# Scaled context product with residual, then capacity-limited top-two mixture-of-experts feed-forward

A Trainium2 kernel in raw Bass, and a series of changes to it. Each change is traced through the code, then its result is given.

Each engine runs its own instruction stream, and named semaphores order the streams against each other. In the first phase PE multiplies scaled rows by the context in four batches, the result rows in `x_all` are stored by SP, and `router` computes expert logits for sixteen tiles of 128 rows in three groups. DVE picks two experts per row, PE counts each row's place within a capacity of 640, and Pool scatters row notes into `lists`. In the second phase eight experts run in turn: PE multiplies gathered rows by fp16 high and low halves of `w1`, with tiles alternating between the two banks of `mm1[0]`, ACT and DVE build the hidden values and split `w2`, and DVE combines the products into `acc` for Pool to scatter back. Meanwhile SP reloads `w1_stage` and `w2_stage` for the next expert, and DVE takes the peaks that set its scales.

## The inputs

The reference program's inputs, by name, type and shape:

~~~text
x: float32 [4, 512, 512]
ctx_2048: float32 [4, 512, 512]
g_xattn: float32 [1]
g_ffn: float32 [1]
L0_ffn_Wg: float32 [512, 8]
L0_ffn_w1: float32 [8, 512, 2048]
L0_ffn_w2: float32 [8, 2048, 512]
~~~

## The kernel

This version passes the check below. Parts that the changes do not touch are left out, as marked.

~~~python
from contextlib import ExitStack
import concourse.bass as bass
from concourse import mybir
F32 = mybir.dt.float32
F16 = mybir.dt.float16
BF16 = mybir.dt.bfloat16
I32 = mybir.dt.int32
ALU = mybir.AluOpType
ACT = mybir.ActivationFunctionType
X = mybir.AxisListType.X
P = 128
B, T, D = 4, 512, 512
E, F = 8, 2048
S = B * T
C = 640
MT = T // P
NT = S // P
KD = D // P
NF = F // P
NS = C // P
WIDE = 512
FULL = WIDE // P
REST = C - WIDE
PART = 32
PARTS = REST // PART
ORDER = [0, 1, FULL, 2, 3]
EPS = 1e-5
FP8_MAX = 448.0
ACT_EPS, W_EPS = 1e-4, 1e-6
EXPONENT = 0x7F800000
HALF_BIAS = 0x1FC00000
SNAP = 2.0 ** 20 * (1.0 + 2.0 ** -6)
SNAP_MIN = 1.5 * 2.0 ** 14 * (1.0 + 2.0 ** -6)
JC = KD * MT
GROUPS = ((0, 8), (8, 12), (12, 16))
W1_TILES = (0, 1, 3, 7)
NORMS = ((0, 4), (4, 8), (8, 12), (12, 15), (15, 16))
FIRST_KEPT = 6
W_TOP = 32.0
NORM_TOP = 1024.0
W_LEAST = 2.0 ** -100
NORM_LEAST = 2.0 ** -60
GATE_SCALE = 2.0 ** 14
SKIP = 4096.0
FREE_NOTES = 4
COPIES = 16
def need(eng, sem, value):
    if not isinstance(value, int) or value > 0:
        eng.wait_ge(sem, value)
def alone(eng, sem):
    eng.sem_inc(sem, 1)
class Chain:
    def __init__(self, eng, sem, base, steps):
        self.eng, self.sem, self.base, self.steps, self.n = eng, sem, base, steps, 0
    def step(self, ins):
        ins.then_inc(self.sem, 1)
        self.n += 1
        self.eng.wait_ge(self.sem, self.base + self.n)
    def end(self):
        assert self.n == self.steps, (self.n, self.steps)
def build(nc, x, ctx_in, g_xattn, g_ffn, wg, w1, w2, out, xsplit, lists):
    with ExitStack() as stack:
        def sb(name, shape, dt):
            return stack.enter_context(nc.sbuf_tensor(name, shape, dt))
        def ps(name, shape, dt):
            return stack.enter_context(nc.psum_tensor(name, shape, dt))
        def sem(name):
            return stack.enter_context(nc.semaphore(name))
# ... lines 69 to 81 left out
        KB = 256
        region = sb("region", [P, 102 * KB], F32)
        def cut(start_kib, kib, dt=F32):
            piece = region[:, start_kib * KB:(start_kib + kib) * KB]
            return piece if dt == F32 else piece.bitcast(dt)
# ... lines 87 to 111 left out
        def room(start_kib, kib, dt=F32):
            piece = rooms[:, start_kib * KB:(start_kib + kib) * KB]
            return piece if dt == F32 else piece.bitcast(dt)
# ... lines 115 to 149 left out
        first_code = sb("first_code", [P, E], F32)
        marks = sb("marks", [P, NT, 1], F16)
        notes = sb("notes", [P, 2, NT, 2], F32)
        goals = sb("goals", [P, 2, NT], I32)
        code_of = sb("code_of", [P, 2, NT], F32)
        unused = sb("unused", [P, 2, NT], F32)
        zeros = sb("zeros", [P, 2 * E * C // P], F32)
        here_gates = sb("here_gates", [P, 2, NT, E], F32)
        entries = sb("entries", [P, NS, 2], F32)
        slot_now = sb("slot_now", [P, NT], F32)
        found = sb("found", [P, NS, 3], F32)
        empty = sb("empty", [P, NS], F32)
        row_next = sb("row_next", [P, NS], I32)
        back_next = sb("back_next", [P, NS], I32)
        back_now = sb("back_now", [P, NS], I32)
        unscale_now = sb("unscale_now", [P, 2], F32)
        gate_now = sb("gate_now", [P, NS], F32)
        gate_rest = sb("gate_rest", [P, 2], F32)
        is_small = sb("is_small", [P, E], F32)
        top1 = sb("top1", [P, NF], F32)
        top2 = sb("top2", [P, KD], F32)
        peak = sb("peak", [P, 2], F32)
        spare = sb("spare", [P, 2], F32)
        peak_all = sb("peak_all", [P, 2], F32)
        unit = sb("unit", [P, 2], F32)
        w_scale = sb("w_scale", [P, 2], F32)
        w_unscale = sb("w_unscale", [P, 2], F32)
        above = cut(40, 4).rearrange("p (i e f) -> p i e f", i=NT, e=E)
        equal = cut(44, 4).rearrange("p (i e f) -> p i e f", i=NT, e=E)
        mm1 = [ps(f"mm1_{i}", [P, 2, 512], F32) for i in range(2)]
        mm2 = [ps(f"mm2_{i}", [P, D], F32) for i in range(2)]
        marks_ps = ps("marks_ps", [P, 512], F32)
        xT_ps = ps("xT_ps", [P, 2 * KD, P], F16)
        def products(f):
            return mm1[0][:, f % 2, :]
# ... lines 185 to 198 left out
        def group_of(i):
            return [i0 <= i < i1 for i0, i1 in GROUPS].index(True)
        def norm_of(i):
            return [i0 <= i < i1 for i0, i1 in NORMS].index(True)
        def logits_of(g):
            return late_logit_ps if g == 2 else logit_ps
        def xqT_of(b):
            return xqT[b % 2].rearrange("p (m k t) -> p m k t", m=MT, k=KD)
# ... lines 207 to 215 left out
        late_logit_ps = mm1[0][:, 1, 0:NT * E].rearrange("p (i e) -> p i e", i=NT)
        def first_onehot(i):
            if i < FIRST_KEPT:
                return cut(32, 8, F16)[:, i * C:(i + 1) * C]
            return cut(48, 16, F16)[:, (i - FIRST_KEPT) * C:(i - FIRST_KEPT + 1) * C]
# ... lines 221 to 245 left out
        FIND_STEPS, SCALE_STEPS, NOW_STEPS = 1, 3, 5
        WF = NF // KD
        block = stack.enter_context(nc.Block())
        @block.sync
        def _(sp):
# ... lines 251 to 253 left out
            def first_w1():
                for k in range(KD):
                    sp.dma_start(w1_stage[:, k, :], w1_t[0, :, k, :]).then_inc(w1_in[k], 16)
# ... lines 257 to 265 left out
            def store_rows(b):
                sp.wait_ge(q["prod_read"], (b + 1) * MT)
                sp.dma_start(out_t[b], x_all[:, b * MT:(b + 1) * MT, :]).then_inc(q["rows_out"], 16)
            first_w1()
            sp.wait_ge(q["prod_done"], 2 * MT)
# ... lines 271 to 275 left out
            def turn_slots(n):
                sp.wait_ge(q["mm1_done"], n * NF)
                alone(sp, q["sp_passed"])
                for s in range(NS):
                    if s == FULL:
                        sp.wait_ge(q["rest_first"], n)
                        alone(sp, q["sp_passed"])
                        sp.wait_ge(q["rest_more"], n * (PARTS - 1))
                        alone(sp, q["sp_passed"])
                    sp.wait_ge(x_got[s], 16 * n + 16)
                    alone(sp, q["sp_passed"])
                    sp.dma_start_transpose(xT[:, :, s * P:(s + 1) * P], x_slots[:, s, :]).then_inc(xT_in[s], 16)
            def load_w1_part(e, k, after):
                sp.wait_ge(q["w1_lo"], after * KD + k + 1)
                if W1_TILES[k] > 0:
                    alone(sp, q["sp_passed"])
                    sp.wait_ge(q["mm1_done"], after * NF + W1_TILES[k])
                alone(sp, q["sp_passed"])
                sp.dma_start(w1_stage[:, k, :], w1_t[e, :, k, :]).then_inc(w1_in[k], 16)
            def load_w2_part(e, k, after):
                sp.wait_ge(q["w2_lo"], after * NF + WF * (k + 1))
                alone(sp, q["sp_passed"])
                sp.dma_start(w2_stage[:, WF * k:WF * (k + 1), :],
                             w2_t[e, :, WF * k:WF * (k + 1), :]).then_inc(w2_in[k], 16)
            sp.wait_ge(x_got[FULL - 1], 16)
            alone(sp, q["sp_passed"])
            load_w1_part(1, 0, 0)
            sp.wait_ge(x_got[FULL], 16)
            sp.dma_start_transpose(xT[:, :, FULL * P:NS * P], x_slots[:, FULL, :]).then_inc(xT_in[FULL], 16)
            def weights(e):
                load_w1_part(e + 1, 1, e)
                load_w1_part(e + 1, 2, e)
                load_w2_part(e + 1, 0, e)
                load_w1_part(e + 1, 3, e)
                for k in range(1, KD):
                    load_w2_part(e + 1, k, e)
                turn_slots(e + 1)
            with nc.sync.Fori(0, E - 2) as e:
                weights(e)
                load_w1_part(e + 2, 0, e + 1)
            weights(E - 2)
        @block.gpsimd
        def _(pool):
            for t, v in ((eps4, 4.0 * EPS), (eps_row, 4.0 * D * D * EPS), (unit448, 1.0 / FP8_MAX), (ident32, 0.0), (ones32, 1.0), (ident16, 0.0),
                         (before, 0.0), (ones16, 1.0), (lower_e, 0.0), (spare, 0.0), (zeros, 0.0)):
                last = nc.gpsimd.memset(t[:], v)
            last.then_inc(q["const_base"], 1)
            pool.wait_ge(q["const_base"], 1)
            for t in (ident32, ident16):
                last = nc.gpsimd.affine_select(out=t[:, :], in_=t[:, :], compare_op=ALU.not_equal, fill=1.0, base=0,
# ... lines 326 to 338 left out
            nc.gpsimd.iota(marks[:, :, 0], [[P, NT]], base=1, channel_multiplier=1,
                           allow_small_or_imprecise_dtypes=True).then_inc(q["consts"], 1)
            pool.dma_start(wg_sb[:, :, :], wg_t).then_inc(q["consts_in"], 16)
            pool.dma_start(lists_flat, zeros[:, :]).then_inc(q["zeros_in"], 16)
            def by_blocks(b, scales):
                parts = ctx[b].rearrange("p (j n) -> p j n", n=P)
                return nc.gpsimd.tensor_tensor(parts, parts, scales.unsqueeze(2).broadcast_to([P, JC, P]), ALU.mult)
            def context_up(b):
                pool.wait_ge(q["c_up_ready"], b + 1)
                by_blocks(b, c_up[:, b, :]).then_inc(c_upped[b], 1)
            def context_down(b):
                pool.wait_ge(q["c_rounded"], b + 1)
                by_blocks(b, c_deq[:, b, :]).then_inc(c_ready[b], 1)
# ... lines 352 to 378 left out
            def weight_peak(j, n):
                pool.wait_ge(q[f"peak{j + 1}_in"], n)
                alone(pool, q["pool_passed"])
                nc.gpsimd.partition_all_reduce(peak_all[:, j:j + 1], peak[:, j:j + 1], P,
                                               bass.bass_isa.ReduceOp.max).then_inc(q[f"peak{j + 1}_out"], 1)
            def gather_x(n, first=False):
                pool.wait_ge(q["idx_ready"], n + 1)
                if not first:
                    for s in range(NS):
                        pool.wait_ge(xT_in[s], 16 * n)
                alone(pool, q["pool_passed"])
                for s in range(NS):
                    pool.indirect_dma_start(
                        x_slots[:, s, :], None, xsplit,
                        bass.IndirectOffsetOnAxis(ap=row_next[:, s:s + 1], axis=0)).then_inc(x_got[s], 16)
            def gather_acc():
                for s in range(NS):
                    pool.indirect_dma_start(
                        acc[:, s, :], None, out_rows,
                        bass.IndirectOffsetOnAxis(ap=row_next[:, s:s + 1], axis=0)).then_inc(acc_got[s], 16)
            def scatter(e, s):
                pool.wait_ge(q["combined"], e * NS + ORDER.index(s) + 2)
                alone(pool, q["pool_passed"])
                pool.indirect_dma_start(
                    out_rows, bass.IndirectOffsetOnAxis(ap=back_now[:, s:s + 1], axis=0), acc[:, s, :], None,
                    bounds_check=S - 1, oob_is_err=False).then_inc(rows_back[s], 16)
            def note_after(j):
                return (j - FREE_NOTES) * 4 // 7 + 1
            nc.gpsimd.partition_all_reduce(spare[:, 0:1], spare[:, 1:2], P, bass.bass_isa.ReduceOp.max)
            pool.wait_ge(q["split_out"], 32 * B)
            gather_x(0, first=True)
            pool.wait_ge(q["zeros_in"], 16)
            pool.wait_ge(q["notes_ready"], 1)
            pool.wait_ge(q["rows_out"], 16 * B)
            gather_acc()
            for i in range(NT):
                for w in range(2):
                    need(pool, q["mm1_done"], min(NF, note_after(2 * i + w)))
                    pool.indirect_dma_start(
                        lists, bass.IndirectOffsetOnAxis(ap=goals[:, w, i:i + 1], axis=0), notes[:, w, i, :], None,
                        bounds_check=E * C - 1, oob_is_err=False).then_inc(q["lists_out"], 16)
            pool.wait_ge(q["lists_out"], 16 * 2 * NT)
            pool.dma_start(entries[:, :, :], lists_t[0]).then_inc(q["entries_in"], 16)
            with nc.gpsimd.Fori(0, E - 1) as e:
                weight_peak(0, e + 1)
                pool.wait_ge(q["now_ready"], e * NOW_STEPS + 1)
# ... lines 425 to 428 left out
                for s in ORDER[1:]:
                    scatter(e, s)
                for s in range(NS):
                    pool.wait_ge(rows_back[s], 16 * e + 16)
                    alone(pool, q["pool_passed"])
# ... lines 434 to 439 left out
        def _(pe):
# ... lines 441 to 446 left out
            def spread_tops(b):
                pe.wait_ge(q["ctop_diag"], b + 1)
                pe.matmul(spread_ps, ones32[0:JC, :], c_most_diag, start=True, stop=True).then_inc(q["ctop_all"], 1)
            def turn_x(b, ms=range(MT)):
                for m in ms:
# ... lines 452 to 454 left out
                    for k in range(KD):
                        mm = pe.transpose(turn_xs[m % 2][:, k, :], xq[b % 2][:, (m * KD + k) * P:(m * KD + k + 1) * P],
                                          ident32[:, :])
                    mm.then_inc(q["xT_turned"], 1)
            def attend(b, ms=range(MT)):
                for m in ms:
                    i = b * MT + m
                    pe.wait_ge(q["xqT_ready"], i + 1)
                    pe.wait_ge(c_ready[b], 1)
                    need(pe, q["prod_read"], i - len(prod) + 1)
                    for k in range(KD):
                        mm = pe.matmul(prod[i % len(prod)], xqT_of(b)[:, m, k, :], ctx[b][:, k * T:(k + 1) * T],
                                       start=(k == 0), stop=(k == KD - 1))
                    mm.then_inc(q["prod_done"], 1)
            def turn_norm(b, ms=range(MT)):
                for m in ms:
                    i = b * MT + m
                    pe.wait_ge(q["xn_ready"], i + 1)
                    need(pe, q["xnT_ready"], i - 1)
                    for k in range(KD):
                        mm = pe.transpose(turn_ns[m % 2][:, k, :], xn[:, m, k * P:(k + 1) * P], ident32[:, :])
                    mm.then_inc(q["xnT_turned"], 1)
            def router(b, ms=range(MT)):
                for m in ms:
                    i = b * MT + m
                    g = group_of(i)
                    if g == 2:
                        pe.wait_ge(q["xqT_ready"], NT)
                    else:
                        pe.wait_ge(q["c_kept"], B)
                        need(pe, q["logits_read"], min(g, 2))
                    pe.wait_ge(q["xnT_ready"], i + 1)
                    if i == 0:
                        pe.wait_ge(q["consts_in"], 16)
                    bank = mm1[0][:, 1, :] if g >= 2 else spare_ps
                    for k in range(KD):
                        mm = pe.matmul(bank[:, i * E:(i + COPIES) * E], xnT[:, m, k, :],
                                       wg_sb[:, k, :].unsqueeze(1).broadcast_to([P, COPIES, E]),
                                       start=(k == 0), stop=(k == KD - 1), skip_group_check=True)
                    mm.then_inc(q["logits_done"], 1)
            def gram(j, k):
                pe.wait_ge((w1_in, w2_in)[j][k], 16)
                need(pe, q["sums_read"], j)
                data = (w1_stage[:, k, :], w2_stage[:, WF * k:WF * (k + 1), :].rearrange("p f d -> p (f d)"))[j]
                tops = data.bitcast(BF16).rearrange("p (c t) -> p c t", t=2)[:, :, 1]
                for c in range(NF):
                    piece = tops[:, c * P:(c + 1) * P]
                    mm = pe.matmul(gram_ps, piece, piece, start=(k == 0 and c == 0), stop=(k == KD - 1 and c == NF - 1),
                                   skip_group_check=True)
                mm.then_inc(q["grammed"], 1)
            def sums(j):
                pe.wait_ge(q["squared"], j + 1)
                pe.matmul(sums_ps, ones32[:, :], squares[:, j:j + 1], start=True, stop=True,
                          skip_group_check=True).then_inc(q["summed"], 1)
            def place(g):
                pe.wait_ge(q["chosen_ready"], g + 1)
                if g == 0:
                    pe.wait_ge(q["xqT_ready"], NT)
                else:
                    pe.wait_ge(q["place_read"], g)
                for j in range(*GROUPS[g]):
                    pe.matmul(place_ps[:, j, :], before[:, :], chosen16[:, j, :], start=(j == 0), stop=False,
                              skip_group_check=True)
                    mm = pe.matmul(place_ps[:, j + 1:NT + 1, :], ones16[:, :],
                                   chosen16[:, j:j + 1, :].broadcast_to([P, NT - j, E]), start=False,
                                   stop=(j == NT - 1), skip_group_check=True)
                mm.then_inc(q["placed"], 1)
            def find_rows(i0, i1):
                for i in range(i0, i1):
                    pe.wait_ge(q["onehot_ready"], i + 1)
                    if i == 0:
                        pe.wait_ge(q["sums_read"], 2)
                    for s in range(NS):
                        mm = pe.matmul(found_ps[:, s, 0:1], first_onehot(i)[:, s * P:(s + 1) * P], marks[:, i, 0:1],
                                       start=(i == 0 and s == 0), stop=(i == NT - 1), skip_group_check=True)
                    mm.then_inc(q["found_done"], 1)
            def turn_slots(s, into):
                pe.wait_ge(x_got[s], 16)
                if s >= 2:
                    pe.wait_ge(xT_in[s - 2], 16)
                for j in range(2 * KD):
                    mm = pe.transpose(into[:, j, :], x_slots[:, s, j * P:(j + 1) * P], ident16[:, :])
                mm.then_inc(q["turned_slots"], 1)
            turn_tops(0)
            spread_tops(0)
            turn_tops(1)
# ... lines 541 to 574 left out
            turn_norm(1, [0])
            router(0, [0, 1, 2])
            turn_norm(1, [1])
            turn_x(3, [1])
            router(0, [3])
            attend(3, [0])
            turn_norm(1, [2])
            router(1, [0])
            turn_norm(1, [3])
            router(1, [1, 2, 3])
            turn_x(3, [2])
            attend(3, [1, 2])
            turn_norm(2, [0])
            turn_x(3, [3])
            turn_norm(2, [1, 2])
            attend(3, [3])
            turn_norm(2, [3])
            router(2, [0, 1])
            place(0)
            sums(1)
            router(2, [2])
            turn_norm(3, [0])
            router(2, [3])
            turn_norm(3, [1])
            router(3, [0])
            turn_norm(3, [2])
            router(3, [1])
            place(1)
            turn_norm(3, [3])
            router(3, [2, 3])
            find_rows(0, 7)
            place(2)
# ... lines 607 to 611 left out
            PASSES = ((0, 0), (0, 1), (1, 0))
# ... lines 613 to 623 left out
            def first_rows():
                wide = F // PARTS
                for k in range(KD):
                    for wh, xh in PASSES:
                        for g in range(PARTS):
                            mm = pe.matmul(rest1_flat[PART * g:PART * (g + 1), :], xT[:, xh * KD + k, WIDE:WIDE + PART],
                                           w1_split[:, wh, k, wide * g:wide * (g + 1)],
                                           start=(k == 0 and wh + xh == 0), stop=(k == KD - 1 and wh == 1))
                return mm
# ... lines 633 to 637 left out
            def second(e, s, last, first=0, end=NF, extra=None):
                if first == 0:
                    pe.wait_ge(q["combined"], e * NS + (1 if s < 2 else ORDER.index(s - 2) + 2))
                for f in range(first, end):
                    if s == 0:
# ... lines 643 to 647 left out
                if end == NF:
                    mm.then_inc(q["mm2_done"], 1)
            def bump(name):
                pe.matmul(rest2[:, 0:E], ident16[:, :], ones16[:, 0:E], start=True, stop=True).then_inc(q[name], 1)
            def end_loop(name):
                pe.matmul(rest_idle, ident16[:, :], ones16[:, 0:E], start=True, stop=True).then_inc(q[name], 1)
            def no_rest(e, last):
                pe.wait_ge(q["rest2_read"], e + 1)
# ... lines 656 to 667 left out
            def small_rest(e, last):
# ... lines 669 to 673 left out
                for j in range(NF // PARTS):
                    for hh, wh in PASSES:
                        for g in range(PARTS):
                            f = g * (NF // PARTS) + j
                            mm = pe.matmul(rest2[PART * g:PART * (g + 1), :], hidden_rest[:, hh, f, 0, :],
                                           w2_split[:, wh, f, :], start=(j == 0 and hh + wh == 0),
                                           stop=(j == NF // PARTS - 1 and hh == 1))
                mm.then_inc(q["rest2_done"], 1)
            def large_rest(e, last):
                with nc.tensor.Fori(1, PARTS) as c:
# ... lines 684 to 694 left out
            def expert(e, last):
                for s in range(FULL):
                    pe.wait_ge(xT_in[s], 16 * e + 16)
                for f in range(NF):
                    pe.wait_ge(q["hidden_done"], e * NF + f + 1)
                    for k in range(KD):
                        for wh, xh in PASSES:
                            if f == 0 and wh + xh == 0:
                                pe.wait_ge(q["w1_hi"], e * KD + k + 1)
                            if f == 0 and wh == 1:
                                pe.wait_ge(q["w1_lo"], e * KD + k + 1)
                            mm = pe.matmul(products(f), w1_split[:, wh, k, f * P:(f + 1) * P], xT[:, xh * KD + k, 0:WIDE],
                                           start=(k == 0 and wh + xh == 0), stop=(k == KD - 1 and wh == 1))
                    mm.then_inc(q["mm1_done"], 1)
                    if f == 1:
                        load = pe.value_load(loads[0:1, bass.ds(e, 1)], min_val=0, max_val=S)
                second(e, 0, last)
                pe.wait_ge(xT_in[FULL], 16 * e + 16)
                with pe.If(load <= WIDE):
                    no_rest(e, last)
                with pe.Else():
                    some_rest(e, last)
                    with pe.If(load <= WIDE + PART):
                        small_rest(e, last)
                    with pe.Else():
                        large_rest(e, last)
                second(e, 2, last)
                second(e, 3, last)
# ... lines 723 to 727 left out
        def _(act):
            def x_tile(b, m):
                return x_all[:, b * MT + m, :]
# ... lines 731 to 754 left out
            def up(b, h):
                act.wait_ge(q["x_up_ready"], b + 1)
                by_parts(b, range(2 * h, 2 * h + 2), x_up).then_inc(x_upped[b], 1)
# ... lines 758 to 767 left out
            def context_up(b):
                act.wait_ge(q["c_up_ready"], b + 1)
                context_by_blocks(b, c_up).then_inc(c_upped[b], 1)
            def context_down(b):
                act.wait_ge(q["c_rounded"], b + 1)
                context_by_blocks(b, c_deq).then_inc(c_ready[b], 1)
# ... lines 774 to 809 left out
            def copy_norm(b, ms):
                for m in ms:
                    need(act, q["logits_done"], (b - 1) * MT + m + 1)
                    act.wait_ge(q["xnT_turned"], b * MT + m + 1)
                    nc.scalar.activation(xnT[:, m, :, :], turn_ns[m % 2], ACT.Copy).then_inc(q["xnT_ready"], 1)
            def halve(b, h):
                need(act, q["split_out"], 32 * b)
# ... lines 817 to 819 left out
            def keep_logits(g):
                tiles = slice(*GROUPS[g])
                act.wait_ge(q["logits_done"], GROUPS[g][1])
                nc.scalar.activation(logits[:, tiles, :], logits_of(g)[:, tiles, :], ACT.Copy).then_inc(q["logits_read"], 1)
            def exponents():
                act.wait_ge(q["exp_in"], 1)
                nc.scalar.activation(prob[:, :, :], prob[:, :, :], ACT.Exp).then_inc(q["exp_out"], 1)
            def first_columns(s):
                act.wait_ge(q["turned_slots"], s + 1)
                nc.scalar.activation(xT[:, :, s * P:(s + 1) * P], xT_banks[s % 2][:, :, :],
                                     ACT.Copy).then_inc(xT_in[s], 16)
            act.dma_start(gains[:, 0:1], g_xattn.unsqueeze(0).broadcast_to([P, 1])).then_inc(q["gains_in"], 16)
            act.dma_start(gains[:, 1:2], g_ffn.unsqueeze(0).broadcast_to([P, 1])).then_inc(q["gains_in"], 16)
            gain()
            first_root(0)
# ... lines 835 to 941 left out
            first_columns(1)
            first_columns(2)
            first_columns(3)
            def expert(e, last):
                for f in range(NF):
                    act.wait_ge(q["mm1_done"], e * NF + f + 1)
                    nc.scalar.activation(hidden[:, 0, f, 0:WIDE], products(f), ACT.Relu).then_inc(q["hidden_hi"], 1)
                    if f == 0:
                        act.wait_ge(q["scale2_ready"], e + 1)
                    nc.scalar.activation(w2_split[:, 0, f, :], w2_stage[:, f, :], ACT.Copy,
                                         scale=w_scale[:, 1:2]).then_inc(q["w2_hi"], 1)
                for c in range(PARTS):
                    if c == 0:
                        act.wait_ge(q["rest_first"], e + 1)
                    else:
                        act.wait_ge(q["rest_more"], e * (PARTS - 1) + c)
                    act.wait_ge(q["rest_lo"], e * PARTS + c + 1)
                    nc.scalar.activation(rest_piece(0, c), rest1, ACT.Relu).then_inc(q["rest_hi"], 1)
                    if c == 0:
                        act.wait_ge(q["rest_turned"], e + 1)
                        act.wait_ge(q["rest_lo"], e * PARTS + 2)
                        for hh in range(2):
                            ins = nc.scalar.activation(
                                hidden_rest[:, hh, :, 0, :].rearrange("p (g j) c -> p g j c", g=PARTS),
                                rest_turns[:, hh, :, :].rearrange("p j (g c) -> p g j c", g=PARTS), ACT.Copy)
                        ins.then_inc(q["rest_kept"], 1)
                if not last:
                    for s in range(KD):
                        split_w1(e + 1, s)
# ... lines 971 to 974 left out
        def _(dve):
            V = nc.vector
# ... lines 977 to 980 left out
            def x_tile(b, m):
                return x_all[:, b * MT + m, :]
            def over(ap, n):
                return ap.unsqueeze(len(ap.shape)).broadcast_to(list(ap.shape) + [n])
            def blocks(ap):
                return ap.rearrange("p (j d) -> p j d", d=P)
# ... lines 987 to 1006 left out
            def row_max(b):
                dve.wait_ge(q["centred"], b + 1)
                prep.step(V.tensor_reduce(x_top, blocks(xq[b % 2]), X, ALU.max, apply_absolute_value=True))
# ... lines 1010 to 1019 left out
            def context_top(b):
                dve.wait_ge(ctx_in_sem[b], 16)
                need(dve, q["ctop_turned"], b)
                V.tensor_reduce(c_top, blocks(ctx[b]), X, ALU.max, apply_absolute_value=True).then_inc(q["ctop"], 1)
            def context_most(b):
                dve.wait_ge(q["ctop_turned"], b + 1)
# ... lines 1026 to 1035 left out
            def context_up(b):
                dve.wait_ge(q["c_up_ready"], b + 1)
                V.tensor_tensor(blocks(ctx[b]), blocks(ctx[b]), over(c_up[:, b, :], P), ALU.mult).then_inc(c_upped[b], 1)
# ... lines 1039 to 1046 left out
            def snap_to(data, mag):
                prep.step(V.scalar_tensor_tensor(data, mag, SNAP_MIN, data, ALU.max, ALU.add))
            def snap_back(data, mag):
                return V.scalar_tensor_tensor(data, mag, SNAP_MIN, data, ALU.max, ALU.subtract)
# ... lines 1051 to 1091 left out
            def first_scale(j):
# ... lines 1093 to 1103 left out
                dve.wait_ge(q[f"scale{j + 1}_ready"], 1)
            def w_peak(n, j):
                parts = (top1, top2)[j]
                V.tensor_reduce(peak[:, j:j + 1], parts[:, :], X, ALU.max).then_inc(q[f"peak{j + 1}_in"], 1)
            def w_scales(n, j, steps):
                ch = Chain(dve, q["scaling"], steps, SCALE_STEPS)
                dve.wait_ge(q[f"peak{j + 1}_out"], n)
                u = unit[:, j:j + 1]
                ch.step(V.tensor_scalar(u, peak_all[:, j:j + 1], W_LEAST, None, ALU.max))
                ch.step(V.tensor_scalar(u.bitcast(I32), u.bitcast(I32), EXPONENT, None, ALU.bitwise_and))
                V.tensor_scalar(w_unscale[:, j:j + 1], u, 1.0 / W_TOP, None, ALU.mult)
                ch.step(V.reciprocal(w_scale[:, j:j + 1], u))
                V.tensor_scalar(w_scale[:, j:j + 1], w_scale[:, j:j + 1], W_TOP, None,
                                ALU.mult).then_inc(q[f"scale{j + 1}_ready"], 1)
                ch.end()
            def peak_w1(n, i):
                if i % (NF // KD) == 0:
                    dve.wait_ge(w1_in[i // (NF // KD)], 16 * n + 16)
                part = w1_stage[:, i // (NF // KD), :].rearrange("p (j f) -> p j f", j=NF // KD)[:, i % (NF // KD), :]
                return V.tensor_reduce(top1[:, i:i + 1], part, X, ALU.max, apply_absolute_value=True)
            def peak_w2(n, k):
                dve.wait_ge(w2_in[k], 16 * n + 16)
                return V.tensor_reduce(top2[:, k:k + 1], w2_stage[:, WF * k:WF * (k + 1), :].rearrange(
                    "p f d -> p (f d)"), X, ALU.max, apply_absolute_value=True)
# ... lines 1128 to 1152 left out
            def first_places(g):
                tiles = slice(*GROUPS[g])
                dve.wait_ge(q["placed"], g + 1)
                prep.step(V.scalar_tensor_tensor(slot_now[:, tiles], place_ps[:, tiles, 0], float(C), chosen[:, tiles, 0],
                                                 ALU.is_lt, ALU.mult))
                V.scalar_tensor_tensor(slot_now[:, tiles], place_ps[:, tiles, 0], 1.0, slot_now[:, tiles], ALU.add,
                                       ALU.mult).then_inc(q["place_read"], 1)
                dve.wait_ge(q["place_read"], g + 1)
            def first_onehots(i0, i1):
                for i in range(i0, i1):
                    if i == 0:
                        dve.wait_ge(q["consts"], 1)
                        dve.wait_ge(q["xT_turned"], NT)
                    elif i == FIRST_KEPT:
                        dve.wait_ge(q["prod_done"], NT)
                    V.tensor_scalar(first_onehot(i), slot_iota[:, :], slot_now[:, i:i + 1], None,
                                    ALU.is_equal).then_inc(q["onehot_ready"], 1)
            def first_rows():
                dve.wait_ge(q["found_done"], NT)
                V.tensor_scalar(row_next[:, :], found_ps[:, :, 0], -1.0, 0.0, ALU.add, ALU.max).then_inc(q["idx_ready"], 1)
                prep.step(V.tensor_scalar(empty[:, :], found_ps[:, :, 0], 0.0, SKIP, ALU.is_equal, ALU.mult))
                V.scalar_tensor_tensor(back_next[:, :], found_ps[:, :, 0], -1.0, empty[:, :], ALU.add,
                                       ALU.add).then_inc(q["rows_found"], 1)
            def places():
                dve.wait_ge(q["place_read"], len(GROUPS))
                prep.step(V.scalar_tensor_tensor(chosen[:, :, :], place_ps[:, 0:NT, :], float(C), chosen[:, :, :],
                                                 ALU.is_lt, ALU.mult))
                prep.step(V.scalar_tensor_tensor(codes[:, :, :], place_ps[:, 0:NT, :], 1.0,
                                                 first_code[:, :].unsqueeze(1).broadcast_to([P, NT, E]), ALU.add, ALU.add))
                prep.step(V.tensor_tensor(codes[:, :, :], codes[:, :, :], chosen[:, :, :], ALU.mult))
# ... lines 1183 to 1185 left out
            def gates():
                dve.wait_ge(q["exp_out"], 1)
                prep.step(V.tensor_reduce(row_a[:, :], prob[:, :, :], X, ALU.add))
                prep.step(V.reciprocal(row_a[:, :], row_a[:, :]))
                prep.step(V.tensor_tensor(prob[:, :, :], prob[:, :, :], over(row_a[:, :], E), ALU.mult))
                prep.step(V.scalar_tensor_tensor(prob[:, :, :], prob[:, :, :], GATE_SCALE, chosen[:, :, :], ALU.mult,
                                                 ALU.mult))
            def notes_of_rows():
                prep.step(V.tensor_reduce(code_of[:, 0, :], codes[:, :, :], X, ALU.max))
                prep.step(V.tensor_reduce(code_of[:, 1, :], codes[:, :, :], X, ALU.add))
                prep.step(V.tensor_tensor(code_of[:, 1, :], code_of[:, 1, :], code_of[:, 0, :], ALU.subtract))
                for w in range(2):
                    here = here_gates[:, w, :, :]
                    prep.step(V.tensor_tensor(here, codes[:, :, :], over(code_of[:, w, :], E), ALU.is_equal))
                    prep.step(V.tensor_tensor(here, here, prob[:, :, :], ALU.mult))
                    V.tensor_reduce(notes[:, w, :, 1], here, X, ALU.add)
                prep.step(V.tensor_scalar(unused[:, :, :], code_of[:, :, :], 0.0, 2 * SKIP, ALU.is_equal, ALU.mult))
                V.scalar_tensor_tensor(goals[:, :, :], code_of[:, :, :], -1.0, unused[:, :, :], ALU.add,
                                       ALU.add).then_inc(q["notes_ready"], 1)
            def list_loads():
                V.tensor_scalar(is_small[:, :], place_ps[:, NT, :], float(WIDE + PART), None, ALU.is_le)
                V.tensor_copy(loads[:, :], place_ps[:, NT, :]).then_inc(q["loads_ready"], 1)
# ... lines 1208 to 1298 left out
            first_onehots(6, 7)
            first_places(1)
            first_onehots(7, 12)
            low_rows(3, 1)
            choose(2)
            powers()
            first_places(2)
            first_onehots(12, 16)
            first_rows()
            places()
            list_loads()
            gates()
            notes_of_rows()
            def expert(e, last):
                n = e + 1
                for f in range(NF):
                    dve.wait_ge(q["hidden_hi"], e * NF + f + 1)
                    V.scalar_tensor_tensor(hidden[:, 1, f, 0:WIDE], products(f), 0.0, hidden[:, 0, f, 0:WIDE],
                                           ALU.max, ALU.subtract).then_inc(q["hidden_done"], 1)
                    dve.wait_ge(q["w2_hi"], e * NF + f + 1)
                    V.scalar_tensor_tensor(w2_split[:, 1, f, :], w2_stage[:, f, :], w_scale[:, 1:2],
                                           w2_split[:, 0, f, :], ALU.mult, ALU.subtract).then_inc(q["w2_lo"], 1)
                    if not last:
                        ins = peak_w1(n, f)
                        if f == NF - 1:
                            ins.then_inc(q["peaked"], 1)
                            dve.wait_ge(q["peaked"], e * 2 + 1)
                            w_peak(n, 0)
                def combine(s):
                    dve.wait_ge(q["mm2_done"], e * FULL + s + 1)
                    V.scalar_tensor_tensor(acc[:, s, :], mm2[s % 2][:, :], gate_now[:, s:s + 1], acc[:, s, :],
                                           ALU.mult, ALU.add).then_inc(q["combined"], 1)
                def low_rest(c):
                    dve.wait_ge(q["rest_hi"], e * PARTS + c + 1)
                    V.scalar_tensor_tensor(rest_piece(1, c), rest1, 0.0, rest_piece(0, c),
                                           ALU.max, ALU.subtract).then_inc(q["rest_lo"], 1)
                def combine_rest():
                    dve.wait_ge(q["rest2_done"], e + 1)
                    ch = Chain(dve, q["rest_sum"], e * PARTS, PARTS)
                    ch.step(V.scalar_tensor_tensor(acc[:, FULL, :], rest2, gate_rest[:, 1:2], acc[:, FULL, :],
                                                   ALU.mult, ALU.add))
                    for g in range(PARTS):
                        ins = V.scalar_tensor_tensor(acc[0:PART, FULL, :], rest2[PART * g:PART * (g + 1), :],
                                                     gate_rest[0:PART, 0:1], acc[0:PART, FULL, :], ALU.mult, ALU.add)
                        if g < PARTS - 1:
                            ch.step(ins)
                        else:
                            ins.then_inc(q["combined"], 1)
                    ch.end()
                    dve.wait_ge(q["combined"], e * NS + ORDER.index(FULL) + 2)
                    alone(dve, q["rest2_read"])
                for s in range(NS):
                    dve.wait_ge(acc_got[s], 16 * e + 16)
                V.tensor_copy(unscale_now[:, :], w_unscale[:, :])
                if not last:
                    w_scales(n, 0, e * 2 * SCALE_STEPS)
                    peak_w2(n, 0)
                    peak_w2(n, 1)
                dve.wait_ge(q["entries_in"], 16 * e + 16)
                ch = Chain(dve, q["now_ready"], e * NOW_STEPS, NOW_STEPS)
                V.tensor_copy(back_now[:, :], back_next[:, :])
                ch.step(V.tensor_scalar(gate_now[:, :], entries[:, :, 1], tanhs[:, 1:2], None, ALU.mult))
                ch.step(V.tensor_scalar(gate_now[:, :], gate_now[:, :], 1.0 / GATE_SCALE, None, ALU.mult))
                ch.step(V.tensor_scalar(gate_now[:, :], gate_now[:, :], unscale_now[:, 0:1], unscale_now[:, 1:2],
                                        ALU.mult, ALU.mult))
                ch.step(V.tensor_tensor(gate_rest[:, 0:1], gate_now[:, FULL:NS], is_small[:, bass.ds(e, 1)], ALU.mult))
                ch.step(V.tensor_tensor(gate_rest[:, 1:2], gate_now[:, FULL:NS], gate_rest[:, 0:1], ALU.subtract))
                ch.end()
                combine(0)
                low_rest(0)
                if not last:
                    read_list(n)
                for c in range(1, PARTS):
                    low_rest(c)
                if not last:
                    peak_w2(n, 2)
                    peak_w2(n, 3).then_inc(q["peaked"], 1)
                    dve.wait_ge(q["peaked"], e * 2 + 2)
                    w_peak(n, 1)
                combine(1)
                combine_rest()
# ... lines 1380 to 1391 left out
_INS = ["x", "ctx_2048", "g_xattn", "g_ffn", "L0_ffn_Wg", "L0_ffn_w1", "L0_ffn_w2"]
def kernel(**inputs):
# ... lines 1394 to 1398 left out
    for name in _INS:
        a = np.ascontiguousarray(np.swapaxes(inputs[name], 1, 2) if name == "ctx_2048" else inputs[name])
        arrays["in_" + name] = a
        args.append(nc.dram_tensor("in_" + name, a.shape, mybir.dt.from_np(a.dtype), kind="ExternalInput").ap())
    args.append(nc.dram_tensor("out_0", (B, T, D), F32, kind="ExternalOutput").ap())
    args.append(nc.dram_tensor("x_split", (S, 2 * D), F16, kind="Internal").ap())
    args.append(nc.dram_tensor("lists", (E * C, 2), F32, kind="Internal").ap())
# ... lines 1406 to 1408 left out
~~~

## The check

Each version is built for the chip and then run in the instruction-level simulator with its race detector on. The run must end, and the outputs must be finite and agree with the reference within bounds. A version can fail by a data race (a PSUM bank conflict among them), a semaphore race, a deadlock, NaN or inf, wrong values, a read of memory that it has not written, or a refusal by the build. The simulator fills memory that was never written with NaN and refuses most reads of bytes that still belong to an earlier tile.

## Change 1, to the kernel above

~~~diff
--- before.py
+++ after.py
@@ -486,11 +486,9 @@
                     pe.wait_ge(q["xnT_ready"], i + 1)
                     if i == 0:
                         pe.wait_ge(q["consts_in"], 16)
-                    bank = mm1[0][:, 1, :] if g >= 2 else spare_ps
                     for k in range(KD):
-                        mm = pe.matmul(bank[:, i * E:(i + COPIES) * E], xnT[:, m, k, :],
-                                       wg_sb[:, k, :].unsqueeze(1).broadcast_to([P, COPIES, E]),
-                                       start=(k == 0), stop=(k == KD - 1), skip_group_check=True)
+                        mm = pe.matmul(logits_of(g)[:, i, :], xnT[:, m, k, :], wg_sb[:, k, :],
+                                       start=(k == 0), stop=(k == KD - 1))
                     mm.then_inc(q["logits_done"], 1)
             def gram(j, k):
                 pe.wait_ge((w1_in, w2_in)[j][k], 16)
~~~

The change makes `router` write one copy of each tile's logits, straight into `logits_of(g)[:, i, :]`, and drops the repeated operand and `skip_group_check`. Two things are to be checked: whether each tile's logits land in the columns that `keep_logits` reads, and whether every `router` accumulation group is legal without `skip_group_check` beside the other groups in its PSUM bank.

`keep_logits` copies `logits_of(g)[:, tiles, :]` once `logits_done` reaches 8, 12 and 16. The new matmul writes `logits_of(g)[:, i, :]`, the same view, with `g = group_of(i)`: tiles 0 to 11 in `logit_ps`, 12 to 15 in `late_logit_ps`. The operand `wg_sb[:, k, :]` is `E` = 8 columns wide, like the output. Each column read is written by its own tile, whose fourth matmul posts `logits_done`.

A group is four matmuls, `k` = 0 to 3, issued back to back on the same eight columns, with `start` on the first and `stop` on the last. It is closed before PE issues anything else. The Trainium skill's page "PSUM — Partial Sum Buffer" states that a starting matmul clears the written bits of its whole bank in the quadrants it writes, whatever columns it covers, and keeps the data. One copy therefore clears exactly what sixteen did, and earlier logits stay readable. `place_ps`, open from `place(0)` to `place(2)`, would already lose its counts in the kernel if it shared those banks, and so would any `gram_ps` group open across a `router` call. `found_ps` opens only after `router(3, [2, 3])`.

Verdict: it passes the check.

Result: the version passed the check.

## Change 2, on top of change 1

~~~diff
--- before.py
+++ after.py
@@ -43,7 +43,6 @@
 GATE_SCALE = 2.0 ** 14
 SKIP = 4096.0
 FREE_NOTES = 4
-COPIES = 16
 def need(eng, sem, value):
     if not isinstance(value, int) or value > 0:
         eng.wait_ge(sem, value)
@@ -162,7 +161,6 @@
         row_next = sb("row_next", [P, NS], I32)
         back_next = sb("back_next", [P, NS], I32)
         back_now = sb("back_now", [P, NS], I32)
-        unscale_now = sb("unscale_now", [P, 2], F32)
         gate_now = sb("gate_now", [P, NS], F32)
         gate_rest = sb("gate_rest", [P, 2], F32)
         is_small = sb("is_small", [P, E], F32)
@@ -587,10 +585,9 @@
             turn_norm(2, [1, 2])
             attend(3, [3])
             turn_norm(2, [3])
-            router(2, [0, 1])
             place(0)
             sums(1)
-            router(2, [2])
+            router(2, [0, 1, 2])
             turn_norm(3, [0])
             router(2, [3])
             turn_norm(3, [1])
@@ -1347,7 +1344,6 @@
                     alone(dve, q["rest2_read"])
                 for s in range(NS):
                     dve.wait_ge(acc_got[s], 16 * e + 16)
-                V.tensor_copy(unscale_now[:, :], w_unscale[:, :])
                 if not last:
                     w_scales(n, 0, e * 2 * SCALE_STEPS)
                     peak_w2(n, 0)
@@ -1357,7 +1353,7 @@
                 V.tensor_copy(back_now[:, :], back_next[:, :])
                 ch.step(V.tensor_scalar(gate_now[:, :], entries[:, :, 1], tanhs[:, 1:2], None, ALU.mult))
                 ch.step(V.tensor_scalar(gate_now[:, :], gate_now[:, :], 1.0 / GATE_SCALE, None, ALU.mult))
-                ch.step(V.tensor_scalar(gate_now[:, :], gate_now[:, :], unscale_now[:, 0:1], unscale_now[:, 1:2],
+                ch.step(V.tensor_scalar(gate_now[:, :], gate_now[:, :], w_unscale[:, 0:1], w_unscale[:, 1:2],
                                         ALU.mult, ALU.mult))
                 ch.step(V.tensor_tensor(gate_rest[:, 0:1], gate_now[:, FULL:NS], is_small[:, bass.ds(e, 1)], ALU.mult))
                 ch.step(V.tensor_tensor(gate_rest[:, 1:2], gate_now[:, FULL:NS], gate_rest[:, 0:1], ALU.subtract))
~~~

The change deletes the constant `COPIES`, removes `unscale_now` so that `gate_now` is scaled from `w_unscale`, and issues `router(2, [0, 1])` after `place(0)` and `sums(1)`. Two things are to be checked: whether `w_unscale` still carries expert `e`'s factors after `w_scales(n, 0, ...)`, and whether `place(0)` and `sums(1)` can complete before `logits_done` counts the postponed tiles.

In DVE's `expert`, `w_scales(n, 0, ...)` runs with `n = e + 1` for every expert but the last. Its line `V.tensor_scalar(w_unscale[:, j:j + 1], u, 1.0 / W_TOP, None, ALU.mult)` with `j` = 0 replaces the first column by a factor from expert `e + 1`'s `w1` peak. The `gate_now` chain stands after it on the same queue and now reads that column. Column 1 is still expert `e`'s, because `w_peak(n, 1)` follows the chain.

The products that `combine` reads were made with `w1` scaled for expert `e`, so the two scales no longer cancel. `u` is masked by `EXPONENT` to a power of two. Each of experts 0 to 6 whose factor differs from its successor's adds its whole contribution to `acc` off by a power of two: finite, and wrong.

`place(0)` uses tiles 0 to 7, for which `logits_done` is already 8, and `sums(1)` waits for `squared`. Counts 9 and 10 are asked for by `copy_norm(3, ...)`, which needs the later `turn_norm(3, ...)` too, so the postponed tiles block nothing. `router` no longer uses `COPIES`.

Verdict: it gives wrong values.

Result: the version gave wrong values.

~~~text
output 0 (4, 512, 512): relative error 2.294e-02 (under 2e-2 is asked for); farthest at (3, 147, 199): 0.6628904938697815 for 1.0136373043060303
~~~

## Change 3, to the kernel above

~~~diff
--- before.py
+++ after.py
@@ -33,7 +33,9 @@
 SNAP_MIN = 1.5 * 2.0 ** 14 * (1.0 + 2.0 ** -6)
 JC = KD * MT
 GROUPS = ((0, 8), (8, 12), (12, 16))
-W1_TILES = (0, 1, 3, 7)
+W1_TILES = (4, 8, 11, 13)
+PEAK_LAG = 8
+FIRST_NOTES = 8
 NORMS = ((0, 4), (4, 8), (8, 12), (12, 15), (15, 16))
 FIRST_KEPT = 6
 W_TOP = 32.0
@@ -410,8 +412,9 @@
             pool.wait_ge(q["zeros_in"], 16)
             pool.wait_ge(q["notes_ready"], 1)
             pool.wait_ge(q["rows_out"], 16 * B)
-            gather_acc()
             for i in range(NT):
+                if i == FIRST_NOTES:
+                    gather_acc()
                 for w in range(2):
                     need(pool, q["mm1_done"], min(NF, note_after(2 * i + w)))
                     pool.indirect_dma_start(
@@ -948,6 +951,7 @@
                     nc.scalar.activation(hidden[:, 0, f, 0:WIDE], products(f), ACT.Relu).then_inc(q["hidden_hi"], 1)
                     if f == 0:
                         act.wait_ge(q["scale2_ready"], e + 1)
+                        act.wait_ge(q["rows_out"], 16 * B)
                     nc.scalar.activation(w2_split[:, 0, f, :], w2_stage[:, f, :], ACT.Copy,
                                          scale=w_scale[:, 1:2]).then_inc(q["w2_hi"], 1)
                 for c in range(PARTS):
@@ -1318,12 +1322,14 @@
                     dve.wait_ge(q["w2_hi"], e * NF + f + 1)
                     V.scalar_tensor_tensor(w2_split[:, 1, f, :], w2_stage[:, f, :], w_scale[:, 1:2],
                                            w2_split[:, 0, f, :], ALU.mult, ALU.subtract).then_inc(q["w2_lo"], 1)
-                    if not last:
-                        ins = peak_w1(n, f)
-                        if f == NF - 1:
-                            ins.then_inc(q["peaked"], 1)
-                            dve.wait_ge(q["peaked"], e * 2 + 1)
-                            w_peak(n, 0)
+                    if not last and f >= PEAK_LAG:
+                        peak_w1(n, f - PEAK_LAG)
+                if not last:
+                    for i in range(NF - PEAK_LAG, NF):
+                        ins = peak_w1(n, i)
+                    ins.then_inc(q["peaked"], 1)
+                    dve.wait_ge(q["peaked"], e * 2 + 1)
+                    w_peak(n, 0)
                 def combine(s):
                     dve.wait_ge(q["mm2_done"], e * FULL + s + 1)
                     V.scalar_tensor_tensor(acc[:, s, :], mm2[s % 2][:, :], gate_now[:, s:s + 1], acc[:, s, :],
~~~

The change raises `W1_TILES`, delays `peak_w1` by `PEAK_LAG` tiles, moves `gather_acc` behind the first `FIRST_NOTES` note tiles, and adds a `rows_out` wait on the scalar engine. Two things are to be checked: whether each `w1_in` load that `peak_w1` awaits can be issued without waiting on later vector work, and whether `gather_acc` fills `acc` before `combine` and after `rows_out`.

SP loads part `k` of `w1` after `mm1_done` passes `after * NF` plus 4, 8, 11 or 13. DVE awaits `w1_in[0]` at `f` = 8, `w1_in[1]` at `f` = 12, and the other two behind the loop. PE's tile `t` needs `hidden_done` at `e * NF + t + 1`. At `f` = 8 DVE has posted 9 of this expert against the 4 needed, at `f` = 12 it has posted 13 against 8, and after the loop 16 against 11 and 13. The `w2` load between parts 2 and 3 needs `w2_lo` at 4, posted at `f` = 3. No load waits on vector work behind its own reader.

Pool waits for `rows_out` at 64, all four stores, before the notes. `gather_acc` follows sixteen scatters, whose largest count is `note_after(15)` = 7, and tiles 0 to 6 need nothing that Pool issues later. DVE awaits `acc_got` between its tile loop and `combine(0)`.

The lag also puts the first `w1_in` wait behind tile 8's `w2_split` write. ACT's wait for `rows_out` at 64 precedes its first `w2_hi`, which DVE's writes await, so all of them follow the stores.

Verdict: it passes the check.

Result: the version passed the check.

## Change 4, on top of change 3

~~~diff
--- before.py
+++ after.py
@@ -292,30 +292,18 @@
                 if W1_TILES[k] > 0:
                     alone(sp, q["sp_passed"])
                     sp.wait_ge(q["mm1_done"], after * NF + W1_TILES[k])
-                alone(sp, q["sp_passed"])
                 sp.dma_start(w1_stage[:, k, :], w1_t[e, :, k, :]).then_inc(w1_in[k], 16)
             def load_w2_part(e, k, after):
                 sp.wait_ge(q["w2_lo"], after * NF + WF * (k + 1))
-                alone(sp, q["sp_passed"])
                 sp.dma_start(w2_stage[:, WF * k:WF * (k + 1), :],
                              w2_t[e, :, WF * k:WF * (k + 1), :]).then_inc(w2_in[k], 16)
-            sp.wait_ge(x_got[FULL - 1], 16)
-            alone(sp, q["sp_passed"])
-            load_w1_part(1, 0, 0)
             sp.wait_ge(x_got[FULL], 16)
             sp.dma_start_transpose(xT[:, :, FULL * P:NS * P], x_slots[:, FULL, :]).then_inc(xT_in[FULL], 16)
-            def weights(e):
-                load_w1_part(e + 1, 1, e)
-                load_w1_part(e + 1, 2, e)
-                load_w2_part(e + 1, 0, e)
-                load_w1_part(e + 1, 3, e)
-                for k in range(1, KD):
+            with nc.sync.Fori(0, E - 1) as e:
+                for k in range(KD):
+                    load_w1_part(e + 1, k, e)
                     load_w2_part(e + 1, k, e)
                 turn_slots(e + 1)
-            with nc.sync.Fori(0, E - 2) as e:
-                weights(e)
-                load_w1_part(e + 2, 0, e + 1)
-            weights(E - 2)
         @block.gpsimd
         def _(pool):
             for t, v in ((eps4, 4.0 * EPS), (eps_row, 4.0 * D * D * EPS), (unit448, 1.0 / FP8_MAX), (ident32, 0.0), (ones32, 1.0), (ident16, 0.0),
@@ -405,16 +393,15 @@
                     out_rows, bass.IndirectOffsetOnAxis(ap=back_now[:, s:s + 1], axis=0), acc[:, s, :], None,
                     bounds_check=S - 1, oob_is_err=False).then_inc(rows_back[s], 16)
             def note_after(j):
-                return (j - FREE_NOTES) * 4 // 7 + 1
+                return (j - FREE_NOTES) * 5 // 9
             nc.gpsimd.partition_all_reduce(spare[:, 0:1], spare[:, 1:2], P, bass.bass_isa.ReduceOp.max)
             pool.wait_ge(q["split_out"], 32 * B)
             gather_x(0, first=True)
             pool.wait_ge(q["zeros_in"], 16)
             pool.wait_ge(q["notes_ready"], 1)
             pool.wait_ge(q["rows_out"], 16 * B)
+            gather_acc()
             for i in range(NT):
-                if i == FIRST_NOTES:
-                    gather_acc()
                 for w in range(2):
                     need(pool, q["mm1_done"], min(NF, note_after(2 * i + w)))
                     pool.indirect_dma_start(
~~~

The change puts all later weight loads into one `Fori` that alternates `load_w1_part` and `load_w2_part`, drops several `alone` calls, alters `note_after`, and moves `gather_acc` ahead of the notes. Two things are to be checked: whether no wait in the alternating order depends on vector work held behind a later load, and whether each load's waits still order it after the last reads of its stage buffer.

SP now issues, per `k`, part `k` of `w1` and then part `k` of `w2`. The `w1` parts need `mm1_done` at `e * NF` plus 4, 8, 11 and 13, and the `w2` parts need `w2_lo` at plus 4, 8, 12 and 16. DVE awaits `w1_in[0]` at `f` = 8, having posted 9 of both `hidden_done` and `w2_lo`. It awaits `w1_in[1]` at `f` = 12, behind `w2_lo` 4, with 13 posted. Parts 2 and 3 are awaited after the loop, behind `w2_lo` 8 and 12, with 16 posted. `peak_w2` comes later still. Every wait is met by work already done.

`load_w2_part` still waits for `w2_lo` at `after * NF + WF * (k + 1)`. DVE posts it with its read of the tile, after ACT's read that `w2_hi` marks. `load_w1_part` keeps its `w1_lo` wait. The dropped `alone` calls only increment `sp_passed`, and one still separates the two waits of `load_w1_part`. Trips 0 to 6 load each part of experts 1 to 7 once.

`gather_acc` still follows `rows_out` at 64, and `note_after(31)` is 15, within expert 0's sixteen tiles.

Verdict: it passes the check.

Result: the version passed the check.

## Change 5, on top of change 4

~~~diff
--- before.py
+++ after.py
@@ -400,8 +400,9 @@
             pool.wait_ge(q["zeros_in"], 16)
             pool.wait_ge(q["notes_ready"], 1)
             pool.wait_ge(q["rows_out"], 16 * B)
-            gather_acc()
             for i in range(NT):
+                if i == FIRST_NOTES:
+                    gather_acc()
                 for w in range(2):
                     need(pool, q["mm1_done"], min(NF, note_after(2 * i + w)))
                     pool.indirect_dma_start(
@@ -938,7 +939,6 @@
                     nc.scalar.activation(hidden[:, 0, f, 0:WIDE], products(f), ACT.Relu).then_inc(q["hidden_hi"], 1)
                     if f == 0:
                         act.wait_ge(q["scale2_ready"], e + 1)
-                        act.wait_ge(q["rows_out"], 16 * B)
                     nc.scalar.activation(w2_split[:, 0, f, :], w2_stage[:, f, :], ACT.Copy,
                                          scale=w_scale[:, 1:2]).then_inc(q["w2_hi"], 1)
                 for c in range(PARTS):
~~~

The change moves `gather_acc` behind the first `FIRST_NOTES` tiles of notes and removes the scalar engine's wait on `rows_out` before its first `w2_split` write. Two things are to be checked: whether `w2_split` can be written while `store_rows` may still be reading `x_all`, and whether `acc_got` can reach its count before `combine` needs `acc`.

`store_rows(3)` reads the last quarter of `x_all`, which takes 32 KiB per partition. `w2_split`, 2 × 16 × 512 fp16 values, also takes 32 KiB. With `w1_stage`, `w2_stage`, `w1_split`, `hidden`, `xT`, `x_slots` and `acc` it makes 190 KiB in use at once. The Trainium skill's page "SBUF — State Buffer" gives about 208 KiB usable, so `x_all` must share bytes with one of them, and the `rows_out` wait before the first `w2_split` write marks which.

DVE's low half waits for `w2_hi`. ACT posts that after `mm1_done` and `scale2_ready`, with `rows_out` no longer among its waits. Pool does await 64, but the counts through which it then reaches DVE, `acc_got` first, are awaited behind the tile loop. The first wait on a load queued behind the stores, `w1_in[0]` in `peak_w1(1, 0)`, stands at `f` = 8 after that tile's write. `w2_split[:, 1, 8, :]`, where the last quarter begins if both buffers start at the same byte, can be overwritten while `store_rows(3)` reads it.

`gather_acc` waits for `mm1_done` up to `note_after(15)` = 6, and expert 0's tiles need no `acc`, so `acc_got` reaches 16 before `combine(0)`. The unordered write remains a race.

Verdict: it fails with a data race.

Result: the version failed with a data race.

~~~text
RaceCondition: Single-core race (core 0)
WRITE(region) without proper synchronization with prior op READ(region) that updates rows_out to 64, but this WRITE only waited on rows_out >= 48. The prior op is SDMA packets on HWDGE queue of SP (qSPDynamicHW) engines 0,1,2,3,4,5,6,7,8,9,10,11,12,13,14,15 (#27 on engine 0).
Prior Instruction I-92 :  SP DMACopy wait:S[prod_read]>=16 out=[dt.float32@out_0_set+786432:[[512, 128], [65536, 4], [1, 512]]] in=[dt.float32@region_set+6144:[[26112, 128], [512, 4], [1, 512]]] queue=qSPDynamicHW mode=Copy oob_is_err=True cce_op=AluOpType.bypass single_packet=False ant_dge_precooked=True  update:S[rows_out]+=16
[cut]
~~~

## Change 6, to the kernel above

~~~diff
--- before.py
+++ after.py
@@ -294,26 +294,15 @@
                 sp.dma_start(w1_stage[:, k, :], w1_t[e, :, k, :]).then_inc(w1_in[k], 16)
             def load_w2_part(e, k, after):
                 sp.wait_ge(q["w2_lo"], after * NF + WF * (k + 1))
-                alone(sp, q["sp_passed"])
                 sp.dma_start(w2_stage[:, WF * k:WF * (k + 1), :],
                              w2_t[e, :, WF * k:WF * (k + 1), :]).then_inc(w2_in[k], 16)
-            sp.wait_ge(x_got[FULL - 1], 16)
-            alone(sp, q["sp_passed"])
-            load_w1_part(1, 0, 0)
             sp.wait_ge(x_got[FULL], 16)
             sp.dma_start_transpose(xT[:, :, FULL * P:NS * P], x_slots[:, FULL, :]).then_inc(xT_in[FULL], 16)
-            def weights(e):
-                load_w1_part(e + 1, 1, e)
-                load_w1_part(e + 1, 2, e)
-                load_w2_part(e + 1, 0, e)
-                load_w1_part(e + 1, 3, e)
-                for k in range(1, KD):
+            with nc.sync.Fori(0, E - 1) as e:
+                for k in range(KD):
+                    load_w1_part(e + 1, k, e)
                     load_w2_part(e + 1, k, e)
                 turn_slots(e + 1)
-            with nc.sync.Fori(0, E - 2) as e:
-                weights(e)
-                load_w1_part(e + 2, 0, e + 1)
-            weights(E - 2)
         @block.gpsimd
         def _(pool):
             for t, v in ((eps4, 4.0 * EPS), (eps_row, 4.0 * D * D * EPS), (unit448, 1.0 / FP8_MAX), (ident32, 0.0), (ones32, 1.0), (ident16, 0.0),
~~~

The change puts the later weight loads into one `Fori` that alternates `load_w1_part` and `load_w2_part`, dropping the early load after `x_got[FULL - 1]` and the `alone` in `load_w2_part`. Two things are to be checked: whether `peak_w1` never waits on a `w1_in` load queued behind a `w2_lo` count not yet reached, and whether each load follows the last reads of its stage buffer.

DVE calls `peak_w1(n, f)` after posting `w2_lo` for tile `f`, and waits for `w1_in[k]` at `f` = 4k. In the new loop part `k` of `w1` stands behind part `k - 1` of `w2`, which needs `w2_lo` at `e * NF + 4k`. At `f` = 4, 8 and 12 DVE has posted 5, 9 and 13 of this expert against 4, 8 and 12. The `mm1_done` counts 1, 3 and 7 need `hidden_done` at those same numbers, also posted. Part 0 has no `mm1_done` wait. It stands behind `turn_slots(e)`, whose `rest_first` at `e` and `rest_more` at `3e` ACT has already awaited in expert `e - 1`; for `e` = 0 it stands behind `x_got[FULL]`, which `gather_x(0, first=True)` fills.

`load_w2_part` waits for `w2_lo` at `after * NF + WF * (k + 1)`, posted by DVE's own read of the part's last tile, which follows ACT's read through `w2_hi`. `load_w1_part` keeps its `w1_lo` wait. The dropped `alone` only increments `sp_passed`. Trips 0 to 6 load each part of experts 1 to 7 once, so `w1_in` and `w2_in` reach `16 * n + 16`.

Verdict: it passes the check.

Result: the version passed the check.

## Change 7, on top of change 4

~~~diff
--- before.py
+++ after.py
@@ -393,7 +393,7 @@
                     out_rows, bass.IndirectOffsetOnAxis(ap=back_now[:, s:s + 1], axis=0), acc[:, s, :], None,
                     bounds_check=S - 1, oob_is_err=False).then_inc(rows_back[s], 16)
             def note_after(j):
-                return (j - FREE_NOTES) * 5 // 9
+                return (j - FREE_NOTES) * 4 // 7 + 1
             nc.gpsimd.partition_all_reduce(spare[:, 0:1], spare[:, 1:2], P, bass.bass_isa.ReduceOp.max)
             pool.wait_ge(q["split_out"], 32 * B)
             gather_x(0, first=True)
~~~

The change alters `note_after`, so that the note scatters into `lists` wait for different counts of `mm1_done`. Two things are to be checked: whether `mm1_done` can reach each awaited count without needing anything that Pool issues afterwards, and whether all the scatters counted by `lists_out` land before `entries` is loaded from `lists_t`.

`note_after(j)` is used in the scatter loop with `j` from 0 to 31. It gives -2 to 0 for the first four, where `need` issues no wait, then 1 at `j` = 4 and 16 at `j` = 31, which equals `NF`. The sixteen tiles of expert 0 on PE wait for `xT_in`, `hidden_done`, `w1_hi` and `w1_lo`. DVE's tiles wait for `hidden_hi`, `w2_hi` and SP's `w1_in`, and ACT's for `mm1_done`, `scale2_ready` and SP's `rows_out`. SP's loads follow `x_got[FULL]`, which `gather_x(0, first=True)` serves ahead of the notes. DVE first asks for `acc_got` and `entries_in` behind its tile loop, so `mm1_done` reaches 16 with Pool still inside the scatter loop.

Each scatter adds 16 to `lists_out`, and there are `2 * NT` = 32 of them. Pool waits for `16 * 2 * NT` = 512, the full sum, so no scatter can be missing when `pool.dma_start(entries[:, :, :], lists_t[0])` is issued. `zeros_in` is awaited before the first scatter, so the zero fill cannot land over a note. The altered counts only move when each scatter is issued.

Verdict: it passes the check.

Result: the version passed the check.
